# A change to a kernel

A Trainium2 kernel in raw Bass. Each change is traced through the code before it is run; then its result is given, and at the end why.

## The inputs

From the reference program:

~~~python
kernel_name = 'mk_seq_preln_d2_jaxref_r8_8c0eea'
~~~

The reference program's inputs, by name, type and shape:

~~~text
L0_attn_x: float32 [4, 512, 128]
L0_attn_W_dq: float32 [64, 128]
L0_attn_W_uq: float32 [128, 64]
L0_attn_W_dkv: float32 [64, 128]
L0_attn_W_uk: float32 [128, 64]
L0_attn_W_uv: float32 [128, 64]
L0_attn_W_o: float32 [128, 128]
L0_ffn_kernel: float32 [128, 128]
L0_ffn_bias: float32 [128]
L0_ffn_a: float32 [128, 16]
L0_ffn_b: float32 [16, 128]
L1_attn_wq_c: float32 [128]
L1_attn_wq_b: float32 [128]
L1_attn_wk_c: float32 [128]
L1_attn_wk_b: float32 [128]
L1_attn_wv_c: float32 [128]
L1_attn_wv_b: float32 [128]
L1_attn_wo_c: float32 [128]
L1_attn_wo_b: float32 [128]
L1_ffn_W_fc: float32 [512, 128]
L1_ffn_W_proj: float32 [128, 512]
~~~

## The kernel

This version passes the check below. Parts that the changes do not touch are left out, as marked.

~~~python
from contextlib import ExitStack
import concourse.bass as bass
from concourse import mybir
F32 = mybir.dt.float32
BF16 = mybir.dt.bfloat16
ALU = mybir.AluOpType
ACT = mybir.ActivationFunctionType
AX_X = mybir.AxisListType.X
P = 128
BATCHES, TOKENS, DIM = 4, 512, 128
HEADS, HEAD_DIM = 16, 8
BLOCKS = TOKENS // P
GROUP = 4
GROUPS = HEADS // GROUP
PAIRS = HEADS // 2
LATENT, RANK = 64, 16
FEATURES = 512
CHUNKS = FEATURES // P
SCALE = float(HEAD_DIM) ** -0.5
LN_EPS = 1e-5
INT4_MAX = 7.0
ROUND = 1.5 * 2.0 ** 23
DECAY, THRESHOLD, STEPS = 0.9, 1.0, 5
MASKED = -1e30
Q_PARTS = (0, 0, 0, 1, 1, 2)
K_PARTS = (0, 1, 2, 0, 1, 0)
HALF = P // 2
MAX_ROW = len(Q_PARTS) * HEAD_DIM
ROWS = MAX_ROW + 2
V_COLS = 2 * (HEAD_DIM + 1)
COUPLES = GROUPS // 2
PHASES = ((0, 0), (0, 1), (0, 2), (1, 0), (0, 3), (1, 1), (1, 2), (1, 3))
PHASE_SLOTS = GROUPS * BLOCKS
SLOTS = len(PHASES) * PHASE_SLOTS
LEAD = 6
UNITS = {
# ... lines 37 to 40 left out
ONE_EACH = tuple((j,) for j in range(GROUP))
BY_HALF = ((0, 2), (1, 3))
TILES = {
# ... lines 44 to 46 left out
ACT_BANKS, DVE_BANKS = 4, 3
def layer_of(slot):
    return PHASES[slot // PHASE_SLOTS][0]
def stack_of(slot):
    return slot // PHASE_SLOTS % 2
def units_of(slot):
    return UNITS[layer_of(slot)][slot % BLOCKS]
def tiles_of(slot):
    return TILES[layer_of(slot)][slot % BLOCKS]
def pair_of(group, jp):
    return 2 * (group % GROUPS) + jp
ALL_GROUPS = SLOTS // BLOCKS
P_RING = 2
def heads_of(fill):
    kind, slot, k = fill
    return tiles_of(slot)[k] if kind == "E" else units_of(slot)[k][1]
def half_of(fill):
    return heads_of(fill)[0] % 2
def pairs_of(slot):
    tiles = [("E", slot, t) for t in range(len(tiles_of(slot)))]
    ahead = slot + LEAD
    units = [("M", ahead, u) for u in range(len(units_of(ahead)))] if ahead < SLOTS else []
    rounds = len(tiles) // 2
    out = []
    for k in range(rounds):
        first, end = (2 * (len(units) // 2 * r // rounds) for r in (k, k + 1))
        out += [tiles[2 * k]] + units[first:end] + [tiles[2 * k + 1]]
    return [out[k:k + 2] for k in range(0, len(out), 2)]
ACT_READS = {"q": ("turn", "q", "k", "v"), "m": ("turn", "turn2", "q", "k"),
# ... lines 76 to 78 left out
DVE_READS = {"q": (), "m": ("linear", "v"), "e": ("out", "chunk1", "chunk3", "count"), "w": ("low_rank",)}
E_LAST = ("turn", "out", "scale2", "turn2", "chunk0", "chunk1", "chunk2", "chunk3", "drive0", "drive1", "decay2",
          "spike1", "fire2", "decay3", "spike2", "fire3", "decay4", "spike3", "fire4", "decay5", "spike4", "fire5",
          "spike5", "count")
LOADS = [("q" if l == 0 else "m", n) for l, n in PHASES]
SIDE_AT = {
    ("w", 0): {"absmax": 0.2, "hankel": 4.8, "int4": 7.9, "low_rank": 10.9, "circulants": 12.9, "bias_order": 12.9,
               "bias_columns": 16.9, "fc_turned": 28.5, "proj_turned": 30.2},
    ("q", 1): {"v": 2.9},
    ("q", 2): {"norm": 8.2, "scale": 9.3, "turn": 10.4, "q": 13.5, "k": 14.5, "v": 16.9},
# ... lines 89 to 98 left out
E_STEPS = {"turn": 2.9, "out": 3.9, "scale2": 5.0, "turn2": 6.2, "fc0": 7.2, "fc1": 7.7, "fc2": 8.2, "fc3": 8.7,
# ... lines 100 to 108 left out
PV_AT, MAX_AT, HEADS_AT, TAKE_HEADS_AT = 0.55, 2.5, 1.5, 0.5
def side_steps():
    at = {s: [] for s in range(SLOTS)}
    for (chain, batch), steps in SIDE_AT.items():
        for name, s in steps.items():
            at[int(s)].append((s - int(s), (chain, name, batch)))
    return at
SIDE_STEPS = side_steps()
def order_of(slot):
    group, at = divmod(slot, BLOCKS)
    pairs = pairs_of(slot)
    out = [(k / len(pairs), ("fill", pair)) for k, pair in enumerate(pairs)]
    if slot > 0:
        out.append((PV_AT, ("pv", slot - 1)))
    if group > 0 and group % 2 == 0:
        if at == int(TAKE_HEADS_AT):
            out.append((TAKE_HEADS_AT % 1, ("take_heads", group // 2 - 1)))
        if at == int(HEADS_AT):
            out.append((HEADS_AT % 1, ("heads", group // 2 - 1)))
    if at == int(MAX_AT) and group + 1 < ALL_GROUPS:
        out.append((MAX_AT % 1, ("max", group + 1)))
    out += [(f, ("side", step)) for f, step in SIDE_STEPS[slot]]
    return [item for _, item in sorted(out, key=lambda x: x[0])]
SETUP_AFTER = {"weights_1": "weights_turned", "weights_2": "weights_1", "weights_3": "weights_2",
               "low_rank": "weights_turned"}
START = [("q", "norm", 0), ("w", "weights_turned", 0), ("w", "weights_1", 0), ("q", "scale", 0), ("w", "weights_2", 0),
         ("q", "turn", 0), ("w", "weights_3", 0), ("q", "norm", 1), ("q", "scale", 1), ("q", "q", 0), ("q", "k", 0),
         ("q", "v", 0), ("q", "turn", 1)]
LEAD_STEPS = {3: [("q", "q", 1)], 4: [("q", "k", 1)]}
ACT_ORDER, DVE_ORDER = [], []
def enter(kind, what):
    if kind == "fill":
        for f in what:
            (ACT_ORDER if f[0] == "E" else DVE_ORDER).append(f)
    elif kind == "max":
        ACT_ORDER.append(("max", what))
    elif kind == "heads":
        DVE_ORDER.append(("heads", what))
    elif kind == "side":
        chain, step, n = what
        if step in ACT_READS[chain]:
            ACT_ORDER.append((chain, step, n))
        elif step in DVE_READS[chain]:
            DVE_ORDER.append((chain, step, n))
for _step in START:
    enter("side", _step)
for _s in range(LEAD):
    enter("fill", [("M", _s, u) for u in range(len(units_of(_s)))])
    for _step in LEAD_STEPS.get(_s, ()):
        enter("side", _step)
    if _s == BLOCKS:
        enter("max", 0)
for _s in range(SLOTS):
# ... lines 162 to 166 left out
ACT_AT = {use: k for k, use in enumerate(ACT_ORDER)}
DVE_AT = {use: k for k, use in enumerate(DVE_ORDER)}
def last_tile(slot):
    return ACT_AT[("E", slot, len(tiles_of(slot)) - 1)]
def last_unit(slot):
    return DVE_AT[("M", slot, len(units_of(slot)) - 1)]
PAIR_HALF = PAIRS // 2
STACK_DMAS = 2 * len(Q_PARTS)
STACK_DONE = 16 * STACK_DMAS
def loads_of(t, part):
    of = Q_PARTS if t == "q" else K_PARTS
    return [(term, half) for term in range(len(of)) if of[term] == part for half in range(2)]
X_NORMED_STEPS = {1: 2, 10: 3}
X_ADDED_STEPS = {22: 1, 38: 2, 54: 3}
def build_program(nc, x_in, w_dq, w_uq, w_dkv, w_uk, w_uv, w_o, ffn_w, ffn_bias, ffn_a, ffn_b,
                  wq_c, wq_b, wk_c, wk_b, wv_c, wv_b, wo_c, wo_b, w_fc, w_proj, out):
    with ExitStack() as ctx:
        def sb(name, shape, dt=F32):
            return ctx.enter_context(nc.sbuf_tensor(name, shape, dt))
        def sem(name):
            return ctx.enter_context(nc.semaphore(name))
        act_banks = [ctx.enter_context(nc.psum_tensor(f"bank_act{k}", [P, 512], F32)) for k in range(ACT_BANKS)]
        dve_banks = [ctx.enter_context(nc.psum_tensor(f"bank_dve{k}", [P, 512], F32)) for k in range(DVE_BANKS)]
        heads_bank = ctx.enter_context(nc.psum_tensor("heads_bank", [P, TOKENS], F32))
# ... lines 191 to 201 left out
        raw_o, raw_int4 = sb("raw_o", [P, P]), sb("raw_int4", [P, P])
        raw_a, raw_b = sb("raw_a", [P, RANK]), sb("raw_b", [RANK, P])
        raw_fc, raw_proj = sb("raw_fc", [P, CHUNKS, P]), sb("raw_proj", [P, FEATURES])
        hankel = sb("hankel", [P, 4, P])
        bias_rows = sb("bias_rows", [1, 2, P])
# ... lines 207 to 211 left out
        first_w = {t: sb(f"first_w{t}", [P, P]) for t in "qk"}
# ... lines 213 to 216 left out
        linear_bias, out_bias = sb("linear_bias", [P, P]), sb("out_bias", [P, P])
        v_bias = sb("v_bias", [P, BLOCKS * P])
        absmax, scale4, inv4 = sb("absmax", [P, 1]), sb("scale4", [P, 2]), sb("inv4", [P, 1])
        int4 = sb("int4", [P, P])
# ... lines 221 to 233 left out
        NORMS = ("q", "m", "m2", "e")
# ... lines 235 to 240 left out
        full = {t: sb(f"full_{t}", [P, TOKENS]) for t in "qk"}
        rest = sb("rest", [P, TOKENS])
        first_rest = {t: sb(f"first_rest_{t}", [P, TOKENS]) for t in "qk"}
        parts = {t: sb(f"parts_{t}", [P, 3, TOKENS], BF16) for t in "qk"}
        heads_all_t = sb("heads_all_t", [P, TOKENS])
        relu = sb("relu", [P, TOKENS])
        hidden = sb("hidden", [P, CHUNKS, TOKENS])
# ... lines 248 to 253 left out
        w_loaded = [sem(f"w_loaded{k}") for k in range(3)]
        w1_loaded, doubled = sem("w1_loaded"), sem("doubled")
# ... lines 256 to 258 left out
        absmax_ready, absmax_all, int4_step = sem("absmax_ready"), sem("absmax_all"), sem("int4_step")
        bias_ready = sem("bias_ready")
        act_full, act_read = sem("act_full"), sem("act_read")
# ... lines 262 to 264 left out
        pv_done, heads_free = sem("pv_done"), sem("heads_free")
        inverted = sem("inverted")
        first_high = {t: sem("first_high_" + t) for t in "qk"}
        first_loaded = {(t, h): sem(f"first_loaded_{t}{h}") for t in "qk" for h in range(2)}
        q_loaded, k_loaded = ([sem(f"{t}_loaded{n}") for n in range(2)] for t in "qk")
# ... lines 270 to 274 left out
        rest_ready = {(l, t): sem(f"rest_ready_{t}{l}") for l in range(2) for t in "qk"}
        middle_ready = {(l, t): sem(f"middle_ready_{t}{l}") for l in range(2) for t in "qk"}
        low_ready = {(l, t): sem(f"low_ready_{t}{l}") for l in range(2) for t in "qk"}
# ... lines 278 to 285 left out
        circ = nc.dram_tensor("circ_twice", (4, 2 * P), F32, kind="Internal")
        circ_ap = circ.ap()
        def last_spike(step, batch):
            return batch == BATCHES - 1 and step == f"spike{STEPS}"
        def act_bank(use):
            return act_banks[ACT_AT[use] % ACT_BANKS]
        def dve_bank(use):
            return dve_banks[DVE_AT[use] % DVE_BANKS]
        def wait(eng, semaphore, value):
            if value > 0:
                eng.wait_ge(semaphore, value)
        def wait_apart(eng, semaphore, value):
            eng.wait_ge(semaphore, value)
            eng.sem_inc(waited, 1)
        def q_blocks(l, kb):
            first = kb * P if l == 0 else 0
            return first, TOKENS - first
        def first_rows(t, h, part):
            for term, half in loads_of(t, part):
                to, first = HALF * half + term * HEAD_DIM, HALF * half + HALF // 2 * h
                yield ((q_stack if t == "q" else k_stack)[0][to:to + HEAD_DIM, PAIR_HALF * h:PAIR_HALF * (h + 1), :],
                       parts[t][first:first + HALF // 2, part, :])
        def prob_at(l, kb, j):
            width = q_blocks(l, kb)[1]
            return [h for tile in TILES[l][kb] for h in tile].index(j) * width, width
        block = ctx.enter_context(nc.Block())
        @block.sync
        def _(sp):
            def load_x(x, batch, loaded):
                sp.dma_start(x[:], x_in[batch].rearrange("(b p) c -> p b c", p=P)).then_inc(loaded, 16)
            load_x(x_normed[0], 0, x_normed_loaded[0])
            for loaded, weights in ((w_loaded[0], ((raw_uq, w_uq), (raw_o, w_o), (raw_a, ffn_a))),
                                    (w_loaded[1], ((raw_dq, w_dq), (raw_uv, w_uv))),
                                    (w_loaded[2], ((raw_dkv, w_dkv), (raw_uk, w_uk), (raw_b, ffn_b), (raw_int4, ffn_w)))):
                for dst, src in weights:
                    sp.dma_start(dst[:], src).then_inc(loaded, 16)
            load_x(x_normed[1], 1, x_normed_loaded[1])
            load_x(x_added, 0, x_added_loaded)
            sp.wait_ge(minus_made, 1)
            for n in range(2):
                for a in range(2):
# ... lines 327 to 330 left out
            def load_first_q(h, part):
                if h == 0 and part == 0:
                    sp.wait_ge(first_high["q"], 1)
                elif h == 0 and part == 1:
                    sp.wait_ge(act_read, ACT_AT[("q", "q", 0)] + 1)
                elif h == 0:
                    sp.wait_ge(low_ready[(0, "q")], 1)
                for dst, src in first_rows("q", h, part):
                    sp.dma_start(dst, src).then_inc(first_loaded[("q", h)], 16)
            def store_result(batch):
                sp.wait_ge(result_ready, batch + 1)
                dst = out[batch].rearrange("(b p) c -> p b c", p=P)
                sp.dma_start(dst, result[:]).then_inc(stored, 16)
            def load_max_rows(group):
                n, first = group // GROUPS % 2, pair_of(group, 0)
                sp.wait_ge(act_read, ACT_AT[("max", group)] + 1)
                for a in range(2):
                    rows = q_stack[n][HALF * a + MAX_ROW:HALF * a + ROWS, first:first + 2, :]
                    sp.dma_start(rows.rearrange("p r (b q) -> p (r b) q", b=BLOCKS),
                                 max_rows[group % 2][16 * a:16 * a + 16, :]).then_inc(max_loaded[group % 2], 16)
            for h in range(2):
                for part in range(3):
                    load_first_q(h, part)
            load_max_rows(0)
            for s in range(SLOTS):
                if s in X_ADDED_STEPS:
                    sp.wait_ge(x1_ready, X_ADDED_STEPS[s])
                    load_x(x_added, X_ADDED_STEPS[s], x_added_loaded)
                if s in X_NORMED_STEPS:
                    batch = X_NORMED_STEPS[s]
                    sp.wait_ge(normed_ready["q"], batch - 1)
                    load_x(x_normed[batch % 2], batch, x_normed_loaded[batch % 2])
                order = order_of(s)
# ... lines 364 to 369 left out
            store_result(BATCHES - 1)
            sp.wait_ge(stored, 16 + 16 * BATCHES)
        @block.gpsimd
        def _(pool):
            steps = [0]
            def then_wait(ins):
                steps[0] += 1
                ins.then_inc(pool_step, 1)
                pool.wait_ge(pool_step, steps[0])
# ... lines 379 to 394 left out
            def inverse_std(k, run):
                wait_apart(pool, mean_ready[k], run + 1)
                pool.tensor_scalar(var_eps[k][:], mean_var[k][:, :, 1], 1.0, LN_EPS, ALU.mult, ALU.add
                                   ).then_inc(eps_added[k], 1)
                pool.wait_ge(eps_added[k], run + 1)
                pool.tensor_tensor(rstd[k][:], var_eps[k][:], minus_half[:], ALU.pow).then_inc(rstd_ready[k], 1)
            pool.tensor_tensor(pick[:, HALF:P], ident[:, 0:HALF], ident[:, HALF:P], ALU.add).then_inc(consts_ready, 1)
            then_wait(pool.affine_select(out=above[:], in_=above[:], pattern=[[-1, 3 * HALF]], compare_op=ALU.is_ge,
                                         fill=MASKED, base=0, channel_multiplier=1))
            then_wait(pool.affine_select(out=below[:], in_=below[:], pattern=[[1, 3 * HALF]], compare_op=ALU.is_ge,
                                         fill=MASKED, base=-HALF, channel_multiplier=-1))
            inverse_std("q", 0)
# ... lines 407 to 412 left out
            def load(t, number, part):
                n = number % 2
                stack, loaded = (q_stack if t == "q" else k_stack)[n], (q_loaded if t == "q" else k_loaded)[n]
                for term, half in loads_of(t, part):
                    first = HALF * half + term * HEAD_DIM
                    pool.dma_start(stack[first:first + HEAD_DIM, :, :], parts[t][HALF * half:HALF * half + HALF, part, :]
                                   ).then_inc(loaded, 16)
            def load_stack(chain, t, part, run):
                number = LOADS.index((chain, run))
                if number > 1 and t == "q" and part == 0:
                    pool.wait_ge(act_full, last_tile((number - 1) * PHASE_SLOTS - 1) + 1)
                load(t, number, part)
            def split(chain, t, run):
                key = (0 if chain == "q" else 1, t)
                middle_runs = run if chain == "q" else run + 1
                pool.wait_ge(act_read, ACT_AT[(chain, t, run)] + 1)
                pool.tensor_tensor(rest[:], full[t][:], parts[t][:, 0, :], ALU.subtract
                                   ).then_inc(rest_ready[key], 1)
                wait_apart(pool, rest_ready[key], run + 1)
                pool.tensor_scalar(parts[t][:, 1, :], rest[:], 1.0, 0.0, ALU.mult, ALU.add
                                   ).then_inc(middle_ready[key], 1)
                pool.wait_ge(middle_ready[key], middle_runs)
                pool.tensor_tensor(parts[t][:, 2, :], rest[:], parts[t][:, 1, :], ALU.subtract
                                   ).then_inc(low_ready[key], 1)
                pool.wait_ge(low_ready[key], run + 1)
            def rows_of(tile):
                return tile[:].rearrange("p (o c) -> p o c", o=1).to_broadcast([P, BLOCKS, P])
            def side(chain, step, n):
                if chain in ("q", "m") and step in ("q", "k"):
                    split(chain, step, n)
                elif chain in ("q", "m") and step.startswith("load"):
                    load_stack(chain, step[-2], int(step[-1]), n)
                elif (chain, step) in (("q", "norm"), ("m", "norm")):
                    inverse_std(chain, n)
                elif (chain, step) == ("m", "add"):
                    phase = PHASES.index((0, n))
                    pool.wait_ge(dve_read, DVE_AT[("heads", 2 * (phase + 1) - 1)] + 1)
                    pool.wait_ge(x_added_loaded, 16 * (n + 1))
                    if n > 0:
                        pool.wait_ge(dve_read, DVE_AT[("m", "linear", n - 1)] + 1)
                    pool.tensor_tensor(x1[:], x_added[:], heads[phase % 2][:], ALU.add).then_inc(x1_ready, 1)
                    pool.wait_ge(x1_ready, n + 1)
                    pool.tensor_tensor(x1_biased[:], x1[:], rows_of(linear_bias), ALU.add).then_inc(x1_biased_ready, 1)
                elif (chain, step) == ("m", "linear"):
                    inverse_std("m2", n)
                elif (chain, step) == ("m", "keep"):
                    if n > 1:
                        pool.wait_ge(dve_read, DVE_AT[("e", "out", n - 2)] + 1)
                    pool.tensor_tensor(x2_biased[n % 2][:], x2[:], rows_of(out_bias), ALU.add).then_inc(x2_biased_ready, 1)
                elif (chain, step) == ("e", "out"):
                    inverse_std("e", n)
                elif chain == "e" and step.startswith("spike") and not last_spike(step, n):
                    k = int(step[-1])
                    if k == 1:
                        wait_apart(pool, act_read, ACT_AT[("e", "drive1", n)] + 1)
                        pool.tensor_scalar(spikes[:, 0, :], drive[:], THRESHOLD, None, ALU.is_gt).then_inc(spike_ready, 1)
                    else:
                        wait_apart(pool, membrane_ready, n * (STEPS - 1) + k - 1)
                        pool.tensor_scalar(spikes[:, k - 1, :], membranes[k % 2][:], -THRESHOLD, None, ALU.is_lt
                                           ).then_inc(spike_ready, 1)
                elif (chain, step) == ("w", "hankel"):
                    pool.wait_ge(doubled, 16 * 8)
                    for w in range(4):
                        window = bass.AP(tensor=circ_ap.tensor, offset=w * 2 * P, ap=[[1, P], [1, P]])
                        pool.dma_start(hankel[:, w, :], window).then_inc(w1_loaded, 16)
                elif (chain, step) == ("w", "absmax"):
                    pool.wait_ge(absmax_ready, 1)
                    pool.partition_all_reduce(scale4[:, 0:1], absmax[:], P, bass.bass_isa.ReduceOp.max
                                              ).then_inc(absmax_all, 1)
                elif (chain, step) == ("w", "bias_order"):
                    pool.wait_ge(w1_loaded, 16 * 14)
                    for k in range(2):
                        pool.tensor_copy(bias_ordered[:, k, :].rearrange("o (a d r) -> o a d r", a=2, d=HEAD_DIM),
                                         bias_rows[:, k, :].rearrange("o (r a d) -> o a d r", a=2, d=HEAD_DIM)
                                         ).then_inc(bias_ready, 1)
            def load_first_k(h, part):
                if h == 0 and part == 0:
                    pool.wait_ge(first_high["k"], 1)
                elif h == 0 and part == 1:
                    pool.wait_ge(act_read, ACT_AT[("q", "k", 0)] + 1)
                elif h == 0:
                    pool.wait_ge(low_ready[(0, "k")], 1)
                for dst, src in first_rows("k", h, part):
                    pool.dma_start(dst, src).then_inc(first_loaded[("k", h)], 16)
            inverse_std("q", 1)
            for h in range(2):
                for part in range(3):
                    load_first_k(h, part)
            for w, c in enumerate((wq_c, wk_c, wv_c, wo_c)):
                twice = circ_ap[w:w + 1, :].rearrange("o (r n) -> o r n", r=2)
                for r in range(2):
                    pool.dma_start(twice[:, r, :], c.rearrange("(o n) -> o n", o=1)).then_inc(doubled, 16)
            for k, b in enumerate((wq_b, wk_b)):
                pool.dma_start(bias_rows[:, k, :], b.rearrange("(o n) -> o n", o=1)).then_inc(w1_loaded, 16)
            for dst, src in [(linear_bias[:], ffn_bias), (out_bias[:], wo_b)] + [
                    (v_bias[:, b * P:(b + 1) * P], wv_b) for b in range(BLOCKS)]:
                pool.dma_start(dst, src.rearrange("(o n) -> o n", o=1).to_broadcast([P, P])).then_inc(w1_loaded, 16)
            pool.dma_start(raw_fc[:], w_fc.rearrange("(f p) c -> p f c", p=P)).then_inc(w1_loaded, 16)
            pool.dma_start(raw_proj[:], w_proj).then_inc(w1_loaded, 16)
            for s in range(LEAD):
                for step in LEAD_STEPS.get(s, ()):
                    side(*step)
            for s in range(SLOTS):
                for kind, what in order_of(s):
                    if kind == "side":
# ... lines 518 to 521 left out
        def _(pe):
            def open_act(use):
                wait(pe, act_read, ACT_AT[use] + 1 - ACT_BANKS)
                return act_bank(use)
            def open_dve(use):
                wait(pe, dve_read, DVE_AT[use] + 1 - DVE_BANKS)
                return dve_bank(use)
            def turn_blocks(to, src):
                for b in range(BLOCKS):
                    last = pe.transpose(to[:, b * P:(b + 1) * P], src[:, b, :], ident[:])
                return last
            def by_token(to, src_t, w):
                for b in range(BLOCKS):
                    last = pe.matmul(to[:, b * P:(b + 1) * P], src_t[:, b * P:(b + 1) * P], w[:], start=True, stop=True)
                return last
# ... lines 537 to 616 left out
            def bank_of(fill):
                return act_bank(fill) if fill[0] == "E" else dve_bank(fill)
# ... lines 619 to 664 left out
            def fill_pair(pair):
                for k in range(2):
                    for f in pair:
                        if k < len(heads_of(f)):
                            kind, slot, at = f
                            last = (score_tile if kind == "E" else score_unit)(slot, at, k)
                            if layer_of(slot) == 1:
                                last.then_inc(act_full if kind == "E" else dve_full, 1)
                    for narrow in (False, True):
                        for f in pair:
                            if layer_of(f[1]) == 0 and k < len(heads_of(f)):
                                last = mask(f, k, narrow)
                                if narrow and k == len(heads_of(f)) - 1:
                                    last.then_inc(act_full if f[0] == "E" else dve_full, 1)
            def turn_max(group):
                bank = open_act(("max", group))
                pe.wait_ge(max_split, group + 1)
                pe.transpose(bank[0:32, 0:P // 2].bitcast(BF16), max_parts[group % 2][:].rearrange("p a t c -> p (a t c)"),
                             ident_bf[:]).then_inc(act_full, 1)
            def turn_heads(couple):
                bank = open_dve(("heads", couple))
                pe.wait_ge(heads_free, couple + 2)
                for b in range(BLOCKS):
                    last = pe.transpose(bank[:, b * P:(b + 1) * P], heads_t[couple % 2][:, b * P:(b + 1) * P], ident[:])
                last.then_inc(dve_full, 1)
# ... lines 690 to 708 left out
            def setup(name):
# ... lines 710 to 743 left out
                elif name == "proj_turned":
                    for f in range(CHUNKS):
                        last = pe.transpose(bank[:, f * P:(f + 1) * P], raw_proj[:, f * P:(f + 1) * P], ident[:])
                last.then_inc(act_full if use in ACT_AT else dve_full, 1)
            pe.wait_ge(consts_ready, 1)
            for step in START:
                side(*step)
            pe.wait_ge(consts_ready, 7)
            for s in range(LEAD):
                for u in range(0, len(units_of(s)), 2):
                    fill_pair((("M", s, u), ("M", s, u + 1)))
                for step in LEAD_STEPS.get(s, ()):
                    side(*step)
                if s == BLOCKS:
                    turn_max(0)
            pe.wait_ge(v_prepared, 4)
# ... lines 760 to 776 left out
        def _(dve):
            def reduce_unit(slot, u):
                l, group = layer_of(slot), slot // BLOCKS
                qb, js = units_of(slot)[u]
                use = ("M", slot, u)
                width = (qb + 1) * P if l == 0 else TOKENS
                to, scores = row_max[group % 2], dve_bank(use)[:, 0:len(js) * width]
                if len(js) == 2:
                    to, scores = to[:, js[0] % 2, :, qb], scores.rearrange("p (j q) -> p j q", j=2)
                else:
                    to = to[:, js[0] % 2, js[0] // 2, qb:qb + 1]
                dve.wait_ge(dve_full, DVE_AT[use] + 1)
                dve.tensor_reduce(to, scores, AX_X, ALU.max).then_inc(dve_read, 1)
            def split_max(group):
                dve.wait_ge(dve_read, last_unit(BLOCKS * (group + 1) - 1) + 1)
                whole = row_max[group % 2][:].rearrange("p a j b -> p a (j b)")
                high, low = max_parts[group % 2][:, :, 0, :], max_parts[group % 2][:, :, 1, :]
                dve.tensor_copy(high, whole).then_inc(max_high, 1)
                dve.wait_ge(max_high, group + 1)
                dve.tensor_tensor(low, whole, high, ALU.subtract).then_inc(max_split, 1)
# ... lines 797 to 810 left out
            def statistics(k, x, run):
                for b in range(BLOCKS):
                    last = dve.bn_stats(stats[k][:, b, :], x[:, b, :])
                last.then_inc(stats_done[k], 1)
                wait_apart(dve, stats_done[k], run + 1)
                for b in range(BLOCKS):
                    last = dve.bn_aggr(mean_var[k][:, b, :], stats[k][:, b, :])
                last.then_inc(mean_ready[k], 1)
            def normalise(k, x, run):
                dve.wait_ge(rstd_ready[k], run + 1)
                for b in range(BLOCKS):
                    last = dve.tensor_scalar(normed[k][:, b, :], x[:, b, :], mean_var[k][:, b, 0:1], rstd[k][:, b:b + 1],
                                             ALU.subtract, ALU.mult)
                last.then_inc(normed_ready[k], 1)
            def blocks(bank):
                return bank[:].rearrange("p (b c) -> p b c", b=BLOCKS)
# ... lines 827 to 910 left out
            def int4_weight():
                dve.wait_ge(absmax_all, 1)
                dve.tensor_scalar(scale4[:, 1:2], scale4[:, 0:1], 1.0 / INT4_MAX, None, ALU.mult).then_inc(int4_step, 1)
                dve.wait_ge(int4_step, 1)
                dve.reciprocal(inv4[:], scale4[:, 1:2]).then_inc(int4_step, 1)
                dve.wait_ge(int4_step, 2)
                dve.tensor_scalar(int4[:], raw_int4[:], inv4[:], ROUND, ALU.mult, ALU.add).then_inc(int4_step, 1)
                dve.wait_ge(int4_step, 3)
                dve.tensor_scalar(int4[:], int4[:], ROUND, -8.0, ALU.subtract, ALU.max).then_inc(int4_step, 1)
                dve.wait_ge(int4_step, 4)
                dve.tensor_scalar(int4[:], int4[:], 7.0, scale4[:, 1:2], ALU.min, ALU.mult).then_inc(int4_step, 1)
            dve.memset(minus_ones[:], -1.0).then_inc(minus_made, 1)
            side("q", "norm", 0)
            side("q", "scale", 0)
            side("q", "norm", 1)
            dve.memset(heads_bank[:], 0.0).then_inc(heads_free, 1)
            dve.wait_ge(act_full, ACT_AT[("q", "turn", 0)] + 1)
            side("q", "scale", 1)
            for t in "qk":
                dve.wait_ge(first_high[t], 1)
                dve.tensor_tensor(first_rest[t][:], act_bank(("q", t, 0))[:], parts[t][:, 0, :], ALU.subtract
                                  ).then_inc(rest_ready[(0, t)], 1)
                dve.wait_ge(act_read, ACT_AT[("q", t, 0)] + 1)
                dve.tensor_tensor(parts[t][:, 2, :], first_rest[t][:], parts[t][:, 1, :], ALU.subtract
                                  ).then_inc(low_ready[(0, t)], 1)
            dve.wait_ge(w_loaded[2], 16 * 4)
            dve.tensor_reduce(absmax[:], raw_int4[:], AX_X, ALU.max, apply_absolute_value=True).then_inc(absmax_ready, 1)
            for n in range(2):
                dve.memset(v_ones[n][:].rearrange("p c g j w -> p (c g j w)"), 0.0).then_inc(v_zeroed, 1)
            dve.wait_ge(v_zeroed, 2)
            for n in range(2):
                for gp in range(2):
                    at = gp * (HEAD_DIM + 1) + HEAD_DIM
                    dve.memset(v_ones[n][:, :, gp, :, at:at + 1], 1.0).then_inc(v_prepared, 1)
            for s in range(LEAD):
                for u in range(len(units_of(s))):
                    reduce_unit(s, u)
                if s == BLOCKS - 1:
# ... lines 949 to 964 left out
        def _(act):
            def copy_out(to, use, width=TOKENS):
                act.wait_ge(act_full, ACT_AT[use] + 1)
                act.copy(to, act_bank(use)[:, 0:width]).then_inc(act_read, 1)
            def exp_tile(slot, t):
                l, kb = layer_of(slot), slot % BLOCKS
                use, js = ("E", slot, t), tiles_of(slot)[t]
                begin, width = prob_at(l, kb, js[0])
                act.wait_ge(act_full, ACT_AT[use] + 1)
                if t == 0 and slot >= P_RING:
                    act.wait_ge(pv_done, slot - P_RING + 1)
                act.activation(probs[slot % P_RING][:, begin:begin + len(js) * width],
                               act_bank(use)[:, 0:len(js) * width], ACT.Exp).then_inc(act_read, 1)
            def take_heads(couple):
                act.wait_ge(pv_done, 2 * BLOCKS * (couple + 1))
                act.copy(heads_t[couple % 2][:], heads_bank[:]).then_inc(heads_free, 1)
            def take_max(group):
                act.wait_ge(act_full, ACT_AT[("max", group)] + 1)
                act.copy(max_rows[group % 2][:], act_bank(("max", group))[0:32, 0:P // 2].bitcast(BF16)).then_inc(act_read, 1)
            def side(chain, step, n):
                use = (chain, step, n)
                if use not in ACT_AT:
                    return
                if chain == "w":
                    setup(step)
                    return
                bank = act_bank(use)
                l = 0 if chain == "q" else 1
                if step == "turn":
                    copy_out({"q": normed_t["q"], "m": normed_t["m"], "e": heads_all_t}[chain][:], use)
                elif step == "turn2":
                    copy_out(normed_t["m2" if chain == "m" else "e"][:], use)
                elif step in ("q", "k"):
                    act.wait_ge(act_full, ACT_AT[use] + 1)
                    number = LOADS.index((chain, n))
                    if number == 1:
                        for h in range(2):
                            act.wait_ge(first_loaded[(step, h)], STACK_DONE)
                    elif number > 1:
                        act.wait_ge((q_loaded if step == "q" else k_loaded)[(number - 1) % 2], number // 2 * STACK_DONE)
                    if number == 0:
                        act.copy(parts[step][:, 0, :], bank[:]).then_inc(first_high[step], 1)
                        act.wait_ge(rest_ready[(0, step)], 1)
                        act.copy(parts[step][:, 1, :], first_rest[step][:]).then_inc(act_read, 1)
                    elif l == 0:
                        act.copy(parts[step][:, 0, :], bank[:])
                        act.copy(full[step][:], bank[:]).then_inc(act_read, 1)
                    else:
                        bias = {"q": bias_q, "k": bias_k}[step]
                        act.activation(parts[step][:, 0, :], bank[:], ACT.Identity, bias=bias[:])
                        act.activation(full[step][:], bank[:], ACT.Identity, bias=bias[:]).then_inc(act_read, 1)
                elif (chain, step) == ("q", "v"):
                    if n < 2:
                        act.wait_ge(v_prepared, 4)
                    act.wait_ge(act_full, ACT_AT[use] + 1)
                    view = bank[:].rearrange("p (c g j d) -> p c g j d", g=2, j=GROUP, d=HEAD_DIM)
                    for gp in range(2):
                        row = gp * (HEAD_DIM + 1)
                        last = act.copy(v_ones[LOADS.index(("q", n)) % 2][:, :, gp, :, row:row + HEAD_DIM], view[:, :, gp])
                    last.then_inc(act_read, 1)
                elif step.startswith("fc"):
                    f = int(step[2:])
                    if n > 0 or f > 0:
                        act.wait_ge(hidden_ready, n * CHUNKS + f)
                    act.wait_ge(act_full, ACT_AT[use] + 1)
                    act.activation(relu[:], bank[:], ACT.Relu).then_inc(act_read, 1)
                    act.wait_ge(act_read, ACT_AT[use] + 1)
                    act.activation(hidden[:, f, :], relu[:], ACT.Square).then_inc(hidden_ready, 1)
                elif step.startswith("drive"):
                    half = int(step[-1])
                    copy_out(drive[:, half * TOKENS // 2:(half + 1) * TOKENS // 2], use, TOKENS // 2)
                elif step.startswith("chunk"):
                    f = int(step[-1])
                    act.wait_ge(hidden_ready, n * CHUNKS + f // 2)
                    act.wait_ge(act_full, ACT_AT[use] + 1)
                    act.activation(relu[:], bank[:], ACT.Relu).then_inc(act_read, 1)
                    act.wait_ge(act_read, ACT_AT[use] + 1)
                    act.activation(hidden[:, f, :], relu[:], ACT.Square).then_inc(hidden_ready, 1)
# ... lines 1043 to 1046 left out
                def put(to, src, scale=1.0):
                    return act.activation(to, src, ACT.Copy, scale=scale)
                def put_ordered(to, src, scale=1.0):
                    return put(to[:].rearrange("c (a d r) -> c a d r", a=2, d=HEAD_DIM),
                               src.rearrange("c (r a d) -> c a d r", a=2, d=HEAD_DIM), scale)
                def put_first(to, src, scale=1.0):
                    for a in range(2):
                        last = put(to[:, HALF * a:HALF * (a + 1)].rearrange("c (h d r) -> c h d r", h=2, d=HEAD_DIM),
                                   src.rearrange("c (h r a d) -> c a h d r", h=2, a=2, d=HEAD_DIM)[:, a], scale)
                    return last
# ... lines 1057 to 1083 left out
                last.then_inc(act_read, 1)
            for step in START:
                side(*step)
            for s in range(LEAD):
                for step in LEAD_STEPS.get(s, ()):
                    side(*step)
            take_max(0)
            for s in range(SLOTS):
                for kind, what in order_of(s):
# ... lines 1093 to 1104 left out
_INS = ['L0_attn_x', 'L0_attn_W_dq', 'L0_attn_W_uq', 'L0_attn_W_dkv', 'L0_attn_W_uk', 'L0_attn_W_uv', 'L0_attn_W_o',
# ... lines 1106 to 1108 left out
_OUTS = [((BATCHES, TOKENS, DIM), 'float32')]
def kernel(**inputs):
# ... lines 1111 to 1116 left out
    for name in _INS:
        a = _np.ascontiguousarray(inputs[name])
        arrays[f"in_{name}_dram"] = a
        args.append(nc.dram_tensor(f"in_{name}_dram", a.shape, _mybir.dt.from_np(a.dtype), kind="ExternalInput").ap())
    for i, (shape, dtype) in enumerate(_OUTS):
        dt = _mybir.dt.from_np(_np.dtype(dtype))
        args.append(nc.dram_tensor(f"out_{i}_dram", shape, dt, kind="ExternalOutput").ap())
# ... lines 1124 to 1128 left out
~~~

## The check

Each version is built for the chip and then run in the instruction-level simulator with its race detector on. The run must end, and the outputs must be finite and agree with the reference within bounds. A version can fail by a data race, a semaphore race, a deadlock, NaN or inf, wrong values, a read of memory that it has not written, or a refusal by the build. The simulator fills memory that was never written with NaN and refuses most reads of bytes that still belong to an earlier tile.

## Change 1, to the kernel above

~~~diff
--- before.py
+++ after.py
@@ -82,7 +82,7 @@
           "spike5", "count")
 LOADS = [("q" if l == 0 else "m", n) for l, n in PHASES]
 SIDE_AT = {
-    ("w", 0): {"absmax": 0.2, "hankel": 4.8, "int4": 7.9, "low_rank": 10.9, "circulants": 12.9, "bias_order": 12.9,
+    ("w", 0): {"absmax": 0.2, "int4": 7.9, "low_rank": 10.9, "circulants": 12.9, "bias_order": 12.9,
                "bias_columns": 16.9, "fc_turned": 28.5, "proj_turned": 30.2},
     ("q", 1): {"v": 2.9},
     ("q", 2): {"norm": 8.2, "scale": 9.3, "turn": 10.4, "q": 13.5, "k": 14.5, "v": 16.9},
@@ -133,8 +133,7 @@
                "low_rank": "weights_turned"}
 START = [("q", "norm", 0), ("w", "weights_turned", 0), ("w", "weights_1", 0), ("q", "scale", 0), ("w", "weights_2", 0),
          ("q", "turn", 0), ("w", "weights_3", 0), ("q", "norm", 1), ("q", "scale", 1), ("q", "q", 0), ("q", "k", 0),
-         ("q", "v", 0), ("q", "turn", 1)]
-LEAD_STEPS = {3: [("q", "q", 1)], 4: [("q", "k", 1)]}
+         ("q", "v", 0), ("q", "turn", 1), ("q", "q", 1), ("q", "k", 1)]
 ACT_ORDER, DVE_ORDER = [], []
 def enter(kind, what):
     if kind == "fill":
@@ -154,8 +153,6 @@
     enter("side", _step)
 for _s in range(LEAD):
     enter("fill", [("M", _s, u) for u in range(len(units_of(_s)))])
-    for _step in LEAD_STEPS.get(_s, ()):
-        enter("side", _step)
     if _s == BLOCKS:
         enter("max", 0)
 for _s in range(SLOTS):
@@ -241,7 +238,7 @@
         full = {t: sb(f"full_{t}", [P, TOKENS]) for t in "qk"}
         rest = sb("rest", [P, TOKENS])
         first_rest = {t: sb(f"first_rest_{t}", [P, TOKENS]) for t in "qk"}
-        parts = {t: sb(f"parts_{t}", [P, 3, TOKENS], BF16) for t in "qk"}
+        parts = {(t, n): sb(f"parts_{t}{n}", [P, 3, TOKENS], BF16) for t in "qk" for n in range(2)}
         heads_all_t = sb("heads_all_t", [P, TOKENS])
         relu = sb("relu", [P, TOKENS])
         hidden = sb("hidden", [P, CHUNKS, TOKENS])
@@ -304,7 +301,7 @@
             for term, half in loads_of(t, part):
                 to, first = HALF * half + term * HEAD_DIM, HALF * half + HALF // 2 * h
                 yield ((q_stack if t == "q" else k_stack)[0][to:to + HEAD_DIM, PAIR_HALF * h:PAIR_HALF * (h + 1), :],
-                       parts[t][first:first + HALF // 2, part, :])
+                       parts[(t, 0)][first:first + HALF // 2, part, :])
         def prob_at(l, kb, j):
             width = q_blocks(l, kb)[1]
             return [h for tile in TILES[l][kb] for h in tile].index(j) * width, width
@@ -351,7 +348,22 @@
             for h in range(2):
                 for part in range(3):
                     load_first_q(h, part)
+            for w, c in enumerate((wq_c, wk_c, wv_c, wo_c)):
+                twice = circ_ap[w:w + 1, :].rearrange("o (r n) -> o r n", r=2)
+                for r in range(2):
+                    sp.dma_start(twice[:, r, :], c.rearrange("(o n) -> o n", o=1)).then_inc(doubled, 16)
+            for k, b in enumerate((wq_b, wk_b)):
+                sp.dma_start(bias_rows[:, k, :], b.rearrange("(o n) -> o n", o=1)).then_inc(w1_loaded, 16)
+            for dst, src in [(linear_bias[:], ffn_bias), (out_bias[:], wo_b)] + [
+                    (v_bias[:, b * P:(b + 1) * P], wv_b) for b in range(BLOCKS)]:
+                sp.dma_start(dst, src.rearrange("(o n) -> o n", o=1).to_broadcast([P, P])).then_inc(w1_loaded, 16)
+            sp.dma_start(raw_fc[:], w_fc.rearrange("(f p) c -> p f c", p=P)).then_inc(w1_loaded, 16)
+            sp.dma_start(raw_proj[:], w_proj).then_inc(w1_loaded, 16)
             load_max_rows(0)
+            sp.wait_ge(doubled, 16 * 8)
+            for w in range(4):
+                window = bass.AP(tensor=circ_ap.tensor, offset=w * 2 * P, ap=[[1, P], [1, P]])
+                sp.dma_start(hankel[:, w, :], window).then_inc(w1_loaded, 16)
             for s in range(SLOTS):
                 if s in X_ADDED_STEPS:
                     sp.wait_ge(x1_ready, X_ADDED_STEPS[s])
@@ -415,24 +427,34 @@
                 stack, loaded = (q_stack if t == "q" else k_stack)[n], (q_loaded if t == "q" else k_loaded)[n]
                 for term, half in loads_of(t, part):
                     first = HALF * half + term * HEAD_DIM
-                    pool.dma_start(stack[first:first + HEAD_DIM, :, :], parts[t][HALF * half:HALF * half + HALF, part, :]
-                                   ).then_inc(loaded, 16)
+                    pool.dma_start(stack[first:first + HEAD_DIM, :, :],
+                                   parts[(t, n)][HALF * half:HALF * half + HALF, part, :]).then_inc(loaded, 16)
             def load_stack(chain, t, part, run):
                 number = LOADS.index((chain, run))
-                if number > 1 and t == "q" and part == 0:
+                if number == 1:
+                    if part == 0:
+                        pool.wait_ge(first_high[t], 2)
+                    elif part == 1:
+                        pool.wait_ge(act_read, ACT_AT[("q", t, 1)] + 1)
+                    else:
+                        pool.wait_ge(low_ready[(0, t)], 2)
+                elif t == "q" and part == 0:
                     pool.wait_ge(act_full, last_tile((number - 1) * PHASE_SLOTS - 1) + 1)
                 load(t, number, part)
             def split(chain, t, run):
                 key = (0 if chain == "q" else 1, t)
-                middle_runs = run if chain == "q" else run + 1
+                if (chain, run) == ("q", 1):
+                    return
+                middle_runs = run - 1 if chain == "q" else run + 1
+                split_parts = parts[(t, LOADS.index((chain, run)) % 2)]
                 pool.wait_ge(act_read, ACT_AT[(chain, t, run)] + 1)
-                pool.tensor_tensor(rest[:], full[t][:], parts[t][:, 0, :], ALU.subtract
+                pool.tensor_tensor(rest[:], full[t][:], split_parts[:, 0, :], ALU.subtract
                                    ).then_inc(rest_ready[key], 1)
                 wait_apart(pool, rest_ready[key], run + 1)
-                pool.tensor_scalar(parts[t][:, 1, :], rest[:], 1.0, 0.0, ALU.mult, ALU.add
+                pool.tensor_scalar(split_parts[:, 1, :], rest[:], 1.0, 0.0, ALU.mult, ALU.add
                                    ).then_inc(middle_ready[key], 1)
                 pool.wait_ge(middle_ready[key], middle_runs)
-                pool.tensor_tensor(parts[t][:, 2, :], rest[:], parts[t][:, 1, :], ALU.subtract
+                pool.tensor_tensor(split_parts[:, 2, :], rest[:], split_parts[:, 1, :], ALU.subtract
                                    ).then_inc(low_ready[key], 1)
                 pool.wait_ge(low_ready[key], run + 1)
             def rows_of(tile):
@@ -470,11 +492,6 @@
                         wait_apart(pool, membrane_ready, n * (STEPS - 1) + k - 1)
                         pool.tensor_scalar(spikes[:, k - 1, :], membranes[k % 2][:], -THRESHOLD, None, ALU.is_lt
                                            ).then_inc(spike_ready, 1)
-                elif (chain, step) == ("w", "hankel"):
-                    pool.wait_ge(doubled, 16 * 8)
-                    for w in range(4):
-                        window = bass.AP(tensor=circ_ap.tensor, offset=w * 2 * P, ap=[[1, P], [1, P]])
-                        pool.dma_start(hankel[:, w, :], window).then_inc(w1_loaded, 16)
                 elif (chain, step) == ("w", "absmax"):
                     pool.wait_ge(absmax_ready, 1)
                     pool.partition_all_reduce(scale4[:, 0:1], absmax[:], P, bass.bass_isa.ReduceOp.max
@@ -498,20 +515,6 @@
             for h in range(2):
                 for part in range(3):
                     load_first_k(h, part)
-            for w, c in enumerate((wq_c, wk_c, wv_c, wo_c)):
-                twice = circ_ap[w:w + 1, :].rearrange("o (r n) -> o r n", r=2)
-                for r in range(2):
-                    pool.dma_start(twice[:, r, :], c.rearrange("(o n) -> o n", o=1)).then_inc(doubled, 16)
-            for k, b in enumerate((wq_b, wk_b)):
-                pool.dma_start(bias_rows[:, k, :], b.rearrange("(o n) -> o n", o=1)).then_inc(w1_loaded, 16)
-            for dst, src in [(linear_bias[:], ffn_bias), (out_bias[:], wo_b)] + [
-                    (v_bias[:, b * P:(b + 1) * P], wv_b) for b in range(BLOCKS)]:
-                pool.dma_start(dst, src.rearrange("(o n) -> o n", o=1).to_broadcast([P, P])).then_inc(w1_loaded, 16)
-            pool.dma_start(raw_fc[:], w_fc.rearrange("(f p) c -> p f c", p=P)).then_inc(w1_loaded, 16)
-            pool.dma_start(raw_proj[:], w_proj).then_inc(w1_loaded, 16)
-            for s in range(LEAD):
-                for step in LEAD_STEPS.get(s, ()):
-                    side(*step)
             for s in range(SLOTS):
                 for kind, what in order_of(s):
                     if kind == "side":
@@ -752,8 +755,6 @@
             for s in range(LEAD):
                 for u in range(0, len(units_of(s)), 2):
                     fill_pair((("M", s, u), ("M", s, u + 1)))
-                for step in LEAD_STEPS.get(s, ()):
-                    side(*step)
                 if s == BLOCKS:
                     turn_max(0)
             pe.wait_ge(v_prepared, 4)
@@ -920,21 +921,6 @@
                 dve.wait_ge(int4_step, 4)
                 dve.tensor_scalar(int4[:], int4[:], 7.0, scale4[:, 1:2], ALU.min, ALU.mult).then_inc(int4_step, 1)
             dve.memset(minus_ones[:], -1.0).then_inc(minus_made, 1)
-            side("q", "norm", 0)
-            side("q", "scale", 0)
-            side("q", "norm", 1)
-            dve.memset(heads_bank[:], 0.0).then_inc(heads_free, 1)
-            dve.wait_ge(act_full, ACT_AT[("q", "turn", 0)] + 1)
-            side("q", "scale", 1)
-            for t in "qk":
-                dve.wait_ge(first_high[t], 1)
-                dve.tensor_tensor(first_rest[t][:], act_bank(("q", t, 0))[:], parts[t][:, 0, :], ALU.subtract
-                                  ).then_inc(rest_ready[(0, t)], 1)
-                dve.wait_ge(act_read, ACT_AT[("q", t, 0)] + 1)
-                dve.tensor_tensor(parts[t][:, 2, :], first_rest[t][:], parts[t][:, 1, :], ALU.subtract
-                                  ).then_inc(low_ready[(0, t)], 1)
-            dve.wait_ge(w_loaded[2], 16 * 4)
-            dve.tensor_reduce(absmax[:], raw_int4[:], AX_X, ALU.max, apply_absolute_value=True).then_inc(absmax_ready, 1)
             for n in range(2):
                 dve.memset(v_ones[n][:].rearrange("p c g j w -> p (c g j w)"), 0.0).then_inc(v_zeroed, 1)
             dve.wait_ge(v_zeroed, 2)
@@ -942,6 +928,22 @@
                 for gp in range(2):
                     at = gp * (HEAD_DIM + 1) + HEAD_DIM
                     dve.memset(v_ones[n][:, :, gp, :, at:at + 1], 1.0).then_inc(v_prepared, 1)
+            side("q", "norm", 0)
+            side("q", "scale", 0)
+            side("q", "norm", 1)
+            dve.memset(heads_bank[:], 0.0).then_inc(heads_free, 1)
+            dve.wait_ge(act_full, ACT_AT[("q", "turn", 0)] + 1)
+            side("q", "scale", 1)
+            for n in range(2):
+                for t in "qk":
+                    dve.wait_ge(first_high[t], n + 1)
+                    dve.tensor_tensor(first_rest[t][:], act_bank(("q", t, n))[:], parts[(t, n)][:, 0, :], ALU.subtract
+                                      ).then_inc(rest_ready[(0, t)], 1)
+                    dve.wait_ge(act_read, ACT_AT[("q", t, n)] + 1)
+                    dve.tensor_tensor(parts[(t, n)][:, 2, :], first_rest[t][:], parts[(t, n)][:, 1, :], ALU.subtract
+                                      ).then_inc(low_ready[(0, t)], 1)
+            dve.wait_ge(w_loaded[2], 16 * 4)
+            dve.tensor_reduce(absmax[:], raw_int4[:], AX_X, ALU.max, apply_absolute_value=True).then_inc(absmax_ready, 1)
             for s in range(LEAD):
                 for u in range(len(units_of(s))):
                     reduce_unit(s, u)
@@ -997,21 +999,22 @@
                 elif step in ("q", "k"):
                     act.wait_ge(act_full, ACT_AT[use] + 1)
                     number = LOADS.index((chain, n))
-                    if number == 1:
+                    split_parts = parts[(step, number % 2)]
+                    if number == 2:
                         for h in range(2):
                             act.wait_ge(first_loaded[(step, h)], STACK_DONE)
-                    elif number > 1:
-                        act.wait_ge((q_loaded if step == "q" else k_loaded)[(number - 1) % 2], number // 2 * STACK_DONE)
-                    if number == 0:
-                        act.copy(parts[step][:, 0, :], bank[:]).then_inc(first_high[step], 1)
-                        act.wait_ge(rest_ready[(0, step)], 1)
-                        act.copy(parts[step][:, 1, :], first_rest[step][:]).then_inc(act_read, 1)
+                    elif number > 2:
+                        act.wait_ge((q_loaded if step == "q" else k_loaded)[number % 2], (number - 1) // 2 * STACK_DONE)
+                    if number < 2:
+                        act.copy(split_parts[:, 0, :], bank[:]).then_inc(first_high[step], 1)
+                        act.wait_ge(rest_ready[(0, step)], number + 1)
+                        act.copy(split_parts[:, 1, :], first_rest[step][:]).then_inc(act_read, 1)
                     elif l == 0:
-                        act.copy(parts[step][:, 0, :], bank[:])
+                        act.copy(split_parts[:, 0, :], bank[:])
                         act.copy(full[step][:], bank[:]).then_inc(act_read, 1)
                     else:
                         bias = {"q": bias_q, "k": bias_k}[step]
-                        act.activation(parts[step][:, 0, :], bank[:], ACT.Identity, bias=bias[:])
+                        act.activation(split_parts[:, 0, :], bank[:], ACT.Identity, bias=bias[:])
                         act.activation(full[step][:], bank[:], ACT.Identity, bias=bias[:]).then_inc(act_read, 1)
                 elif (chain, step) == ("q", "v"):
                     if n < 2:
@@ -1084,9 +1087,6 @@
                 last.then_inc(act_read, 1)
             for step in START:
                 side(*step)
-            for s in range(LEAD):
-                for step in LEAD_STEPS.get(s, ()):
-                    side(*step)
             take_max(0)
             for s in range(SLOTS):
                 for kind, what in order_of(s):
~~~

### Trace

1. Hunks in order.
- `SIDE_AT`: the `hankel` step is removed from the `w` chain.
- `START` gains `("q","q",1)`, `("q","k",1)`. `LEAD_STEPS` goes, with its uses in `enter`, pool, pe and act.
- `parts` becomes four buffers keyed `(t, n)`. `first_rows` reads `parts[(t, 0)]`.
- SP receives the `circ`, `bias_rows`, bias, `raw_fc`, `raw_proj` and `hankel` DMAs (`doubled`, `w1_loaded`). Pool loses them.
- Pool: `load` reads `parts[(t, n)]`; `load_stack` gets waits for number 1; `split` skips `("q",1)`; `middle_runs` becomes `run - 1`.
- DVE: the `v_ones` memsets move to the front; the first-rest loop runs for n = 0, 1.
- ACT: `number < 2` takes the first-batch path; the waits for `number == 2` and `number > 2` change.

2. Does the bank numbering move? Before, `enter` placed q1 after the slot 3 units, k1 after the slot 4 units, then max 0. Those units enter `DVE_ORDER` only, so ACT's sequence was START, q1, k1, max 0, and it still is. `DVE_ORDER` is unchanged as well. PE, ACT and the table agree on this order.

3. Banks of the new DVE reads. The `w` entries of `ACT_READS` are left out, but q0, k0, v0, turn1, q1, k1 are consecutive at i to i+5. `open_act` for q1 (i+4) waits `act_read >= i+1`, which is q0's increment. ACT gives it only after `act.wait_ge(rest_ready[(0, step)], number + 1)`, so DVE has finished reading q0's bank. For k1 the same holds against k0. Within one bank, ACT copies first and increments `first_high`; DVE waits `first_high >= n + 1` before reading. ACT's next read after that is of SBUF `first_rest`. No two engines meet in one bank.

4. Is `first_rest[t]` overwritten too early at n=1? Its ACT reader at n=0 raises `act_read`, and DVE waits `ACT_AT[("q", t, 0)] + 1` before continuing. Its other reader is DVE's own low subtraction, and the `act_read` wait in DVE's loop step between the two covers it: ACT gives that increment only after its wait on `rest_ready`, which a DVE subtraction later than that low subtraction raised. The read-after-write that the Trainium skill's VectorE page warns about is also covered: DVE's `act_read` wait lies beyond ACT's wait on `rest_ready`, hence beyond completion of the first subtraction.

5. Could START now lock up? ACT at v0 waits `v_prepared >= 4`; DVE makes those increments before `norm 0`, depending on nothing but its memsets. DVE then reaches `scale 1`, which needs `rstd_ready["q"] >= 2` from pool's `inverse_std("q", 1)`; its input `mean_ready` comes from DVE's `norm 1`, issued earlier. DVE n=0 waits on ACT q0 and k0. DVE n=1 waits on `first_high >= 2`, which needs PE q1, which needs `normed_t` from turn 1; ACT does that after v0. Every edge points backwards. PE's `side` body is left out, so its exact waits for q1 are not shown. ACT has no work between START and take_max that could make a further weight, so q1 needs nothing that was formerly produced between them by ACT.

6. Counts. `rest_ready[(0,t)]` and `low_ready[(0,t)]` receive two DVE increments, then pool's run 2 gives 3; pool waits `run + 1` = 3, and for run 3 waits 4. `middle_ready` no longer counts run 1: run 2 waits 1, run 3 waits 2. For the m chain the key is 1 and `run + 1` is unchanged. ACT's waits for 1 and 2 on `rest_ready` precede the `act_read` that pool's run 2 requires, so a pool increment cannot meet them.

7. Number 1's loads. Part 0 waits `first_high >= 2` (ACT), part 1 `act_read` of `("q", t, 1)`, part 2 `low_ready >= 2` (DVE). Each writer of `parts[(t, 1)]` is thus covered. The slots of the load steps are left out. `load` uses n = 1 for both stack and parts.

8. Reuse of `parts`. Number 2 overwrites `(t, 0)` after `first_loaded` at 192 for each h: 6 terms times 2 halves, 12 DMAs of 16. Number 3 waits `loaded[1] >= 1*192` (load 1). Number 4 waits `loaded[0] >= 3//2 = 1` (load 2). Number 5 waits `loaded[1] >= 2*192` (loads 1 and 3), number 6 `loaded[0] >= 2*192`, number 7 `loaded[1] >= 3*192`. All match the buffer being overwritten. A later load cannot contribute early, since it follows ACT's write for that number.

9. `full[t]` stays single. Formerly ACT's wait on load `number - 1` also proved pool's read of `full` in the preceding split done; now it waits on `number - 2`. Can ACT at number 3 overwrite `full` while pool reads it for number 2? Number 3 is `("m", 0)`. Its input passes through pool's `x1` add, which waits for `("heads", 1)`, entered at group 4, slot 17. Pool's split of `("q", 2)` belongs to slots 13 and 14 and ends by waiting on `low_ready`. So x1 follows that split, and x1 leads through the normalisation to PE's `act_full`. Ordered.

10. Numbers 4 to 7. PE's M units of number m's phase start at slot 16m - 6, and those scores need stack m. A q step for m+1 placed after that slot comes behind PE's stack wait, hence behind split m; ACT reaches it through `act_full`. Number 2 sits at 13.5, 2.5 before slot 16. The same spacing puts number 4 near 45.5 (after 42) and number 5 near 61.5 (after 58). The relevant `SIDE_AT` lines and `score_unit` are left out, so this edge cannot be fully confirmed. `load_stack` also holds load m until the last tile of slot 16(m-1)-1 is written, so the passing schedule with the old ACT wait already placed these steps late.

11. SP's transfers. `doubled` collects 8 DMAs, 128, and SP waits 16*8 before reading `circ` through `hankel`; that is the completion wait the skill's DMA page demands. `w1_loaded`: 2 + 6 + 1 + 1 + 4 = 14, matching pool's `16 * 14`. None casts, transposes or accumulates, so the SP queue may carry them. `load_max_rows(0)` in front of `hankel` waits for max 0, which needs scores and first loads, all issued earlier; `circulants` and `bias_order` at slot 12 come later. No circle arises.

12. Space: two more bf16 buffers add 2 * 3 * 512 * 2 = 6144 bytes per partition; the total cannot be formed from what is printed.

13. Weighing: the counters, buffers and start order hold. The riskiest access is ACT's write of `full[t]` without the old load wait; for number 3 it is closed by pool's `pool.wait_ge(low_ready[key], run + 1)` ahead of the x1 add, and for later numbers most likely by PE's stack waits. A data race there is the leading alternative. The forecast is a pass.

Verdict before the run: it passes the check (chance of passing: 77 in 100).

### Result

The version passed the check.

## Why change 1 passed

A near version deadlocked:

~~~text
DeadlockException: Deadlock detected!
simulate(): machine quiescent with 22 timeline(s) still parked — deadlock:
  core 0 I-116: parked on SemWait { wait: SyncWait { sync_type: semaphore, id: 120, ant_name: Some("act_read"), wait_mode: sem_ge_imm, wait_value: Some(12), wait_reg: None }, receive_overhead_ns: 0 }
  core 0 I-312: parked on SemWait { wait: SyncWait { sync_type: semaphore, id: 115, ant_name: Some("absmax_ready"), wait_mode: sem_ge_imm, wait_value: Some(1), wait_reg: None }, receive_overhead_ns: 35 }
[cut]
~~~

From that version to this one:

~~~diff
--- before.py
+++ after.py
@@ -922,4 +922,11 @@
                 dve.tensor_scalar(int4[:], int4[:], 7.0, scale4[:, 1:2], ALU.min, ALU.mult).then_inc(int4_step, 1)
             dve.memset(minus_ones[:], -1.0).then_inc(minus_made, 1)
+            for n in range(2):
+                dve.memset(v_ones[n][:].rearrange("p c g j w -> p (c g j w)"), 0.0).then_inc(v_zeroed, 1)
+            dve.wait_ge(v_zeroed, 2)
+            for n in range(2):
+                for gp in range(2):
+                    at = gp * (HEAD_DIM + 1) + HEAD_DIM
+                    dve.memset(v_ones[n][:, :, gp, :, at:at + 1], 1.0).then_inc(v_prepared, 1)
             side("q", "norm", 0)
             side("q", "scale", 0)
@@ -938,11 +945,4 @@
             dve.wait_ge(w_loaded[2], 16 * 4)
             dve.tensor_reduce(absmax[:], raw_int4[:], AX_X, ALU.max, apply_absolute_value=True).then_inc(absmax_ready, 1)
-            for n in range(2):
-                dve.memset(v_ones[n][:].rearrange("p c g j w -> p (c g j w)"), 0.0).then_inc(v_zeroed, 1)
-            dve.wait_ge(v_zeroed, 2)
-            for n in range(2):
-                for gp in range(2):
-                    at = gp * (HEAD_DIM + 1) + HEAD_DIM
-                    dve.memset(v_ones[n][:, :, gp, :, at:at + 1], 1.0).then_inc(v_prepared, 1)
             for s in range(LEAD):
                 for u in range(len(units_of(s))):
~~~

The tightest place is the start order. DVE's loop now covers n = 1, so DVE waits for ACT's q1 and k1 before it goes on. ACT reaches q1 only after `("q", "v", 0)`, where `if n < 2:` makes it run `act.wait_ge(v_prepared, 4)`. The four `v_prepared` increments come from DVE memsets. This version places them directly after `minus_made`, ahead of `side("q", "norm", 0)`, so they depend only on `v_zeroed` from DVE itself, and ACT gets past v0.

The near version kept those memsets behind the absmax reduction, after the loop. DVE at n = 1 then waits `first_high[t] >= 2`, ACT waits `v_prepared >= 4`, and neither moves. Its message shows a wait parked on `absmax_ready` for 1: the reduction that follows the loop was never reached. The `act_read` wait for 12 is likely downstream, on v0 or a later ACT use; the message names no engine, and the printed part shows neither `v_prepared` nor `first_high`. The two versions differ only in the place of the memsets.

The rule comes from the code: each engine runs its program in order, so increments another engine needs must precede the wait on that engine's later work.

On a chip. No chip run of this version is shown, and a pass in the simulator leaves that open.

The trace in hindsight. Step 5 decided it: it set v0's `v_prepared` wait against the place of DVE's memsets. Step 8 holds: "Number 4 waits `loaded[0] >= 3//2 = 1` (load 2)" fits, but "All match" is right only because the first stack-0 load is counted in `first_loaded`; recounted, the values 1, 1, 2, 2, 3 stand. Step 10 rested on left-out `SIDE_AT` lines and `score_unit`, and step 5 on PE's left-out `side`. The result settles the doubt on `full[t]` for numbers 4 to 7 in this simulated run: the race detector reported nothing. Step 12's space total was left open; the build accepted it.

To carry over. When an engine's start-up code gains a wait on a later step of another engine, list every wait that engine meets before that step, and check that the increments stand ahead of the new wait.
